# A change to a kernel

A Trainium2 kernel in Tile for eight cores. Each change is traced through the code before it is run; then its result is given, and at the end why.

## The inputs

From the reference program:

~~~python
kernel_name = 'mk_seq_preln_d1_jaxref_r4_d73c2d'
_drawn_inputs = setup_float32
def setup_float32(seed: int=0):
    np.random.seed(seed)
    _w = jnp.asarray
    def _L0_attn_setup():
        import jax, jax.numpy as jnp
        import numpy as np
        D_MODEL = 256
        NUM_HEADS = 16
        B, S = (1, 1024)
        key = jax.random.key(0)
        kx, kq, kk, kv, ko = jax.random.split(key, 5)
        std = (1.0 / D_MODEL) ** 0.5
        def trunc(k):
            return std * jax.random.truncated_normal(k, -3.0, 3.0, (D_MODEL, D_MODEL), dtype=jnp.float32)
        return {'x': jax.random.normal(kx, (B, S, D_MODEL), dtype=jnp.float32), 'W_Q': trunc(kq), 'W_K': trunc(kk), 'W_V': trunc(kv), 'W_O': trunc(ko)}
    _L0_attn_in = _L0_attn_setup()
    def _L0_ffn_setup():
        import jax, jax.numpy as jnp
        import numpy as np
        HIDDEN = 256
        MOE_FF = 128
        SHARED_FF = 704
        NUM_EXPERTS = 16
        TOP_K = 2
        NORM_TOPK = True
        key = jax.random.key(0)
        ks = jax.random.split(key, 8)
        s = 0.02
        return {'layer_input': jax.random.normal(ks[0], (1, 512, HIDDEN), dtype=jnp.float32), 'gate_w': jax.random.normal(ks[1], (NUM_EXPERTS, HIDDEN), dtype=jnp.float32) * s, 'w_gate_up': jax.random.normal(ks[2], (NUM_EXPERTS, HIDDEN, 2 * MOE_FF), dtype=jnp.float32) * s, 'w_down': jax.random.normal(ks[3], (NUM_EXPERTS, MOE_FF, HIDDEN), dtype=jnp.float32) * s, 'shared_w_gate': jax.random.normal(ks[4], (SHARED_FF, HIDDEN), dtype=jnp.float32) * s, 'shared_w_up': jax.random.normal(ks[5], (SHARED_FF, HIDDEN), dtype=jnp.float32) * s, 'shared_w_down': jax.random.normal(ks[6], (HIDDEN, SHARED_FF), dtype=jnp.float32) * s, 'shared_gate_w': jax.random.normal(ks[7], (1, HIDDEN), dtype=jnp.float32) * s}
    _L0_ffn_in = _L0_ffn_setup()
    _d = {'L0_attn_x': _L0_attn_in['x'], 'L0_attn_W_Q': _L0_attn_in['W_Q'], 'L0_attn_W_K': _L0_attn_in['W_K'], 'L0_attn_W_V': _L0_attn_in['W_V'], 'L0_attn_W_O': _L0_attn_in['W_O'], 'L0_ffn_gate_w': _L0_ffn_in['gate_w'], 'L0_ffn_w_gate_up': _L0_ffn_in['w_gate_up'], 'L0_ffn_w_down': _L0_ffn_in['w_down'], 'L0_ffn_shared_w_gate': _L0_ffn_in['shared_w_gate'], 'L0_ffn_shared_w_up': _L0_ffn_in['shared_w_up'], 'L0_ffn_shared_w_down': _L0_ffn_in['shared_w_down'], 'L0_ffn_shared_gate_w': _L0_ffn_in['shared_gate_w']}
    _x0 = _d['L0_attn_x']
    _d['L0_attn_x'] = jax.random.normal(jax.random.fold_in(jax.random.key(0), 1), (8, 512, 256), dtype=_x0.dtype)
    del _x0
    return _d
def setup_float32(seed=0):
    import zlib
    import numpy as np
    out = dict(_drawn_inputs(seed))
    spreads = {}
    factors = {'L0_ffn_gate_w': 7.261,
     'L0_ffn_w_gate_up': 6.734,
     'L0_ffn_w_down': 6.73,
     'L0_ffn_shared_w_gate': 4.117,
     'L0_ffn_shared_w_up': 4.06,
     'L0_ffn_shared_w_down': 4.078,
     'L0_ffn_shared_gate_w': 8.0}
    for name, (base, spread) in spreads.items():
        noise = np.random.default_rng([zlib.crc32(name.encode()), seed]).standard_normal(out[name].shape)
        drawn = base * np.exp(spread * noise) if base else spread * noise
        out[name] = jnp.asarray(drawn.astype(out[name].dtype))
    for name, factor in factors.items():
        out[name] = (out[name] * factor).astype(out[name].dtype)
    return out
def setup_inputs():
    return {k: jnp.asarray(v).astype(jnp.bfloat16) for k, v in setup_float32(0).items()}
~~~

## The kernel

This version passes the check below.

~~~python
from contextlib import ExitStack
import concourse.bass as bass
import concourse.tile as tile
from concourse import mybir
from concourse.masks import make_identity
BF = mybir.dt.bfloat16
HF = mybir.dt.float16
F32 = mybir.dt.float32
ALU = mybir.AluOpType
ACT = mybir.ActivationFunctionType
P = 128
S = 512
D = 256
NT = 4
H = 16
E = 16
FF = 704
FB = 6
EPS = 1e-5
DEN_MIN = 1e-20
DEN_MAX = 1e30
BIG = 3.0e38
SILU_FROM = 2
GUARD = 128
FLAG = (0, 16, 0, 0)
def input_shard_spec():
    return {"L0_attn_x": (("core_a", "core_b", "hbm"), None, None)}
class Kernel:
    def __init__(self, tc, ins, outs, ctx):
        self.tc, self.nc, self.ins, self.out = tc, tc.nc, ins, outs[0]
        self.kept = {}
        self.late = []
        self.redo = False
        self.pool = ctx.enter_context(tc.tile_pool(name="main", bufs=1))
        self.wk = ctx.enter_context(tc.tile_pool(name="work", bufs=2))
        self.dram = ctx.enter_context(tc.tile_pool(name="dram", bufs=1, space=bass.MemoryType.DRAM))
        self.ps = ctx.enter_context(tc.tile_pool(name="ps", bufs=1, space=bass.MemoryType.PSUM))
    def sb(self, shape, dt, name):
        if name not in self.kept:
            self.kept[name] = self.pool.tile(shape, dt, name=name)
        return self.kept[name]
    def gu(self, shape, dt):
        return self.ps.tile(shape, dt, name="gu", bufs=2)
    def one(self, shape, dt):
        return self.ps.tile(shape, dt, name="acc", bufs=1)
    def sc(self, shape, dt):
        return self.ps.tile(shape, dt, name="sc", bufs=4)
    def load(self):
        nc, ins, sb = self.nc, self.ins, self.sb
        self.wkT = sb([P, 2, H, 32], BF, "wkT")
        self.wqT = sb([P, 2, H, 32], BF, "wqT")
        nc.vector.memset(self.wkT[:], 0.0)
        nc.vector.memset(self.wqT[:], 0.0)
        self.x = sb([P, NT, D], BF, "x")
        x = ins["L0_attn_x"][0].rearrange("(i p) d -> p i d", p=P)
        nc.sync.dma_start(out=self.x[:, 0:1], in_=x[:, 0:1])
        self.wraw = {}
        for k, eng in (("K", nc.scalar), ("Q", nc.sync), ("V", nc.sync), ("O", nc.sync)):
            if k == "V":
                nc.sync.dma_start(out=self.x[:, 1:], in_=x[:, 1:])
            t = sb([P, 2, D], BF, "w" + k)
            eng.dma_start(out=t[:], in_=ins["L0_attn_W_" + k].rearrange("(t p) d -> p t d", p=P))
            self.wraw[k] = t
        self.gw = sb([32, D], BF, "gw")
        nc.vector.memset(self.gw[:], 0.0)
        nc.sync.dma_start(out=self.gw[0:E, :], in_=ins["L0_ffn_gate_w"][:, :])
        nc.sync.dma_start(out=self.gw[E : E + 1, :], in_=ins["L0_ffn_shared_gate_w"][:, :])
        self.sgT = sb([P, 2, FB * P], BF, "sgT")
        self.suT = sb([P, 2, FB * P], BF, "suT")
        for t, k in ((self.sgT, "L0_ffn_shared_w_gate"), (self.suT, "L0_ffn_shared_w_up")):
            for dk in range(2):
                nc.sync.dma_start_transpose(out=t[:, dk, 0:FF], in_=ins[k][:, dk * P : (dk + 1) * P])
        self.sdr = sb([P, 2, FF], BF, "sdr")
        nc.sync.dma_start(out=self.sdr[:], in_=ins["L0_ffn_shared_w_down"].rearrange("(t p) f -> p t f", p=P))
        self.wgu = sb([P, E, 2, 256], BF, "wgu")
        self.wdn = sb([P, E, D], BF, "wdn")
        for q in range(4):
            for e in range(4 * q, 4 * q + 4, 2):
                nc.sync.dma_start(
                    out=self.wgu[:, e : e + 2],
                    in_=ins["L0_ffn_w_gate_up"][e : e + 2].rearrange("e (k p) f -> p e k f", p=P),
                )
            nc.sync.dma_start(
                out=self.wdn[:, 4 * q : 4 * q + 4],
                in_=ins["L0_ffn_w_down"][4 * q : 4 * q + 4].rearrange("e f d -> f e d"),
            )
    def warm(self, n):
        nc = self.nc
        if not hasattr(self, "z"):
            self.z = self.sb([P, 256], BF, "warm")
            nc.vector.memset(self.z[:], 0.0)
        pm = self.ps.tile([P, D], F32, name="acc", bufs=1)
        for _ in range(n):
            nc.tensor.matmul(pm[:], lhsT=self.z[:, 0:P], rhs=self.z[:], start=True, stop=True)
    def constants(self):
        nc, sb = self.nc, self.sb
        self.ident = sb([P, P], BF, "ident")
        make_identity(nc, self.ident[:])
        self.idh = sb([P, P], HF, "idh")
        nc.vector.tensor_copy(self.idh[:], self.ident[:])
        nc.vector.memset(sb([P, 1], BF, "one")[:], 1.0)
        self.mhalf = sb([P, NT], F32, "mhalf")
        nc.vector.memset(self.mhalf[:], -0.5)
        self.eps = sb([P, NT], F32, "eps")
        nc.vector.memset(self.eps[:], EPS)
        self.wvT = sb([P, 2, D], BF, "wvT")
        self.woT = sb([P, 2, D], BF, "woT")
        self.qT = [sb([P, 4, P], HF, f"qT{t}") for t in range(NT)]
        self.kT = [sb([P, 4, P], HF, f"kT{t}") for t in range(NT)]
        self.stat = [None] * NT
        self.xn = sb([P, NT, D], HF, "xn")
    def more_constants(self):
        nc, sb = self.nc, self.sb
        self.vaug = sb([P, NT, H, 17], HF, "vaug")
        self.causal = sb([P, P], BF, "causal")
        nc.gpsimd.memset(self.causal[:], 1.0)
        nc.gpsimd.affine_select(
            out=self.causal[:], in_=self.causal[:], pattern=[[1, P]],
            compare_op=ALU.is_ge, fill=0.0, base=0, channel_multiplier=-1,
        )
        nc.gpsimd.memset(self.vaug[:, :, :, 16:17], 1.0)
        nc.gpsimd.memset(sb([P, D + FLAG[1]], BF, "ob_1")[:], 0.0)
        self.sdT = sb([P, FB, D], BF, "sdT")
        for t in (self.sgT, self.suT):
            nc.gpsimd.memset(t[:, :, FF:], 0.0)
        nc.gpsimd.memset(self.sdT[64:P, FB - 1, :], 0.0)
        self.rep = [sb([P, 8], F32, f"rep{p}") for p in range(NT)]
        for p in range(NT):
            nc.gpsimd.memset(self.rep[p][:], BIG)
    def stats(self, x, n, tag):
        nc = self.nc
        st = self.wk.tile([P, n, 6], F32, name=tag + "st")
        mv = self.wk.tile([P, n, 2], F32, name=tag + "mv")
        rs = self.wk.tile([P, n], F32, name=tag + "rs")
        for i in range(n):
            nc.vector.bn_stats(out=st[:, i, :], in_=x[:, i, :])
        for i in range(n):
            nc.vector.bn_aggr(out=mv[:, i, :], in_=st[:, i, :])
        nc.gpsimd.tensor_tensor(out=rs[:], in0=mv[:, :, 1], in1=self.eps[:, 0:n], op=ALU.add)
        nc.gpsimd.tensor_tensor(out=rs[:], in0=rs[:], in1=self.mhalf[:, 0:n], op=ALU.pow)
        return mv, rs
    def transposes(self, pt, pieces, ident=None):
        ident = ident or self.ident
        for i, src in pieces:
            r, c = src.shape
            self.nc.tensor.transpose(pt[0:c, i, 0:r], src, ident[0:r, 0:r])
    def ln1(self, lo, hi):
        mv, rs = self.stats(self.x[:, lo:hi], hi - lo, f"ln1{lo}")
        for i in range(lo, hi):
            self.stat[i] = (mv[:, i - lo, 0:1], rs[:, i - lo : i - lo + 1])
    def norm1(self, t):
        self.nc.vector.tensor_scalar(
            out=self.xn[:, t, :], in0=self.x[:, t, :], scalar1=self.stat[t][0], scalar2=self.stat[t][1],
            op0=ALU.subtract, op1=ALU.mult,
        )
    def qkv_weights(self, k, alloc):
        nc, w = self.nc, self.wraw[k]
        pt = alloc([P, 8, P], BF)
        self.transposes(pt, [(2 * dk + o, w[:, o, dk * P : (dk + 1) * P]) for dk in range(2) for o in range(2)])
        yield
        if k in "QK":
            dst = self.wqT if k == "Q" else self.wkT
            for dk in range(2):
                (nc.vector.tensor_copy if k == "Q" else nc.scalar.copy)(
                    dst[:, dk, :, 0:16], pt[:, 2 * dk : 2 * dk + 2, :].rearrange("p t (h e) -> p (t h) e", e=16)
                )
        else:
            dst = self.wvT if k == "V" else self.woT
            copy = nc.scalar.copy
            copy(dst[:].rearrange("p a b -> p (a b)"), pt[:, 0:4, :].rearrange("p a b -> p (a b)"))
        yield
    def qkv(self, t):
        nc, xn = self.nc, self.xn
        pt = (self.one if t == 1 else self.sc)([P, 8, P], HF)
        self.transposes(pt, [(dk, xn[:, t, dk * P : (dk + 1) * P]) for dk in range(2)], self.idh)
        yield
        xnT = self.wk.tile([P, 2, P], HF, name="xnT", bufs=4)
        (nc.scalar.copy if t >= 2 else nc.vector.tensor_copy)(xnT[:], pt[:, 0:2, :])
        yield
        for wT, dst in ((self.wkT, self.kT), (self.wqT, self.qT)):
            pm = self.sc([P, 4, P], F32)
            for g in range(4):
                for dk in range(2):
                    nc.tensor.matmul(
                        pm[:, g, :], lhsT=wT[:, dk, 4 * g : 4 * g + 4, :].rearrange("p h e -> p (h e)"),
                        rhs=xnT[:, dk, :], start=dk == 0, stop=dk == 1,
                    )
            if dst is self.qT or t == 1:
                nc.scalar.copy(dst[t][:], pm[:])
            else:
                nc.vector.tensor_copy(dst[t][:], pm[:])
        pm = (self.sc if t else self.gu)([P, S], F32)
        for dk in range(2):
            nc.tensor.matmul(
                pm[:, 0:D], lhsT=xnT[:, dk, :], rhs=self.wvT[:, dk, :], start=dk == 0, stop=dk == 1,
            )
        nc.scalar.copy(self.vaug[:, t, :, 0:16], pm[:, 0:D].rearrange("p (h e) -> p h e", e=16))
        yield
    def gate_weights(self):
        nc = self.nc
        self.gwT = self.sb([P, 2, 32], BF, "gwT")
        pt = self.gu([P, 8, P], BF)
        self.transposes(pt, [(dk, self.gw[:, dk * P : (dk + 1) * P]) for dk in range(2)])
        yield
        nc.vector.tensor_copy(self.gwT[:], pt[:, 0:2, 0:32])
        yield
    def down_weights(self, f0):
        nc = self.nc
        pt = (self.sc if f0 else self.gu)([P, 8, P], BF)
        self.transposes(
            pt,
            [
                ((f - f0) * 2 + t, self.sdr[:, t, f * P : f * P + (P if f < 5 else 64)])
                for f in range(f0, f0 + 3) for t in range(2)
            ],
        )
        yield
        n = 3 if f0 == 0 else 2
        nc.vector.tensor_copy(
            self.sdT[:, f0 : f0 + n, :].rearrange("p f d -> p (f d)"),
            pt[:, 0 : 2 * n, :].rearrange("p a b -> p (a b)"),
        )
        if f0:
            nc.vector.tensor_copy(self.sdT[0:64, 5, :], pt[0:64, 4:6, :].rearrange("p a b -> p (a b)"))
        yield
    GS = (4, 2, 1, 1)
    def scores(self, p, m):
        nc = self.nc
        nb, gs = p + 1, self.GS[p]
        scs = [self.sc([P, gs, nb, P], F32) for _ in range(4)]
        for gi in range(gs):
            for kt in range(nb):
                for j in range(4):
                    r = slice(32 * j, 32 * j + 32)
                    nc.tensor.matmul(
                        scs[j][:, gi, kt, :], lhsT=self.kT[kt][r, m * gs + gi, :], rhs=self.qT[p][r, m * gs + gi, :],
                        start=True, stop=True,
                    )
        self.pr[p, m] = self.wk.tile([P, 4, gs, nb, P], BF, name="pr", bufs=3)
        self.scs = scs
    def exps(self, p, m, js):
        nc, pr, gs = self.nc, self.pr[p, m], self.GS[p]
        for j in js:
            nc.scalar.activation(out=pr[:, j], in_=self.scs[j][:], func=ACT.Exp, scale=0.25)
            if p == 0 and not self.redo:
                nc.vector.tensor_tensor(
                    out=pr[:, j, :, p, :], in0=pr[:, j, :, p, :],
                    in1=self.causal[:].unsqueeze(1).to_broadcast([P, gs, P]), op=ALU.mult,
                )
    def mask(self, p, m, j):
        pr = self.pr[p, m]
        self.nc.gpsimd.affine_select(
            out=pr[:, j : j + 2, :, p, :], in_=pr[:, j : j + 2, :, p, :], pattern=[[0, 2], [0, self.GS[p]], [1, P]],
            compare_op=ALU.is_ge, fill=0.0, base=0, channel_multiplier=-1,
        )
    def new_py(self, p):
        bank = self.ps.tile([P, S], F32, name="py", bufs=1)
        self.py[p] = bank[:, 0 : H * 17].rearrange("p (h e) -> p h e", e=17)
        self.rest[p] = bank[:, H * 17 :]
    def values(self, p, m):
        nc = self.nc
        nb, gs = p + 1, self.GS[p]
        if m == 0 and p < 2:
            self.new_py(p)
        py = self.py[p]
        pr = self.pr[p, m]
        for j in range(4):
            for gi in range(gs):
                h = 4 * (m * gs + gi) + j
                for kt in range(nb):
                    nc.tensor.matmul(
                        py[:, h, :], lhsT=pr[:, j, gi, kt, :], rhs=self.vaug[:, kt, h, :],
                        start=m == 0 and j == 0 and gi == 0 and kt == 0, stop=kt == nb - 1, skip_group_check=True,
                    )
    def safe(self, p, py):
        nc = self.nc
        ok = self.wk.tile([P, H], F32, name="ok")
        nc.vector.tensor_scalar(out=ok[:], in0=py[:, :, 16], scalar1=DEN_MAX, scalar2=None, op0=ALU.is_le)
        nc.vector.scalar_tensor_tensor(
            out=self.sb([P, NT, H], BF, "flags")[:, p, :], in0=py[:, :, 16], scalar=DEN_MIN, in1=ok[:],
            op0=ALU.is_ge, op1=ALU.mult,
        )
    def count_safe(self, every):
        nc = self.nc
        pf = self.sc([1, 8], F32)
        nc.tensor.matmul(pf[:], lhsT=self.sb([P, 1], BF, "one")[:], rhs=every[:, :, D], start=True, stop=True)
        yield
        self.count = self.sb([1, 1], mybir.dt.int32, "count")
        nc.vector.tensor_reduce(out=self.count[:], in_=pf[:], axis=mybir.AxisListType.X, op=ALU.min)
        yield
    def subtract_max(self):
        nc, wk = self.nc, self.wk
        kb = self.sb([P, 4], F32, "kb")
        kc = self.sb([P, 1], F32, "kc")
        nc.gpsimd.memset(kb[:], 0.0)
        nc.gpsimd.affine_select(
            out=kb[:], in_=kb[:], pattern=[[-32, 4]], compare_op=ALU.not_equal, fill=64.0, base=-16,
            channel_multiplier=1,
        )
        nc.vector.tensor_reduce(out=kc[:], in_=kb[:], axis=mybir.AxisListType.X, op=ALU.add)
        fut = self.sb([P, P], F32, "future")
        nc.gpsimd.memset(fut[:], 0.0)
        nc.gpsimd.affine_select(
            out=fut[:], in_=fut[:], pattern=[[-1, P]], compare_op=ALU.is_ge, fill=-BIG, base=0, channel_multiplier=1,
        )
        for p in range(NT):
            nb = p + 1
            mm = wk.tile([P, 4, 4, 32], HF, name="mm")
            nc.vector.memset(mm[:], 0.0)
            for g in range(4):
                for j in range(4):
                    r = slice(32 * j, 32 * j + 32)
                    sc = self.sc([P, nb, P], F32)
                    for kt in range(nb):
                        nc.tensor.matmul(
                            sc[:, kt, :], lhsT=self.qT[p][r, g, :], rhs=self.kT[kt][r, g, :], start=True, stop=True
                        )
                    dg = wk.tile([P, P], F32, name="dg")
                    mx = wk.tile([P, 2], F32, name="mx")
                    nc.vector.tensor_tensor(out=dg[:], in0=sc[:, p, :], in1=fut[:], op=ALU.add)
                    nc.vector.tensor_reduce(out=mx[:, 0:1], in_=dg[:], axis=mybir.AxisListType.X, op=ALU.max)
                    if p:
                        nc.vector.tensor_reduce(
                            out=mx[:, 1:2], in_=sc[:, 0:p, :], axis=mybir.AxisListType.XY, op=ALU.max
                        )
                        nc.vector.tensor_tensor(out=mx[:, 0:1], in0=mx[:, 0:1], in1=mx[:, 1:2], op=ALU.max)
                    nc.vector.tensor_scalar(
                        out=mm[:, g, j, 16:17], in0=mx[:, 0:1], scalar1=-1.0 / 64, scalar2=None, op0=ALU.mult
                    )
            pt = self.sc([P, 4, P], HF)
            self.transposes(
                pt, [(g, mm[:, g].rearrange("p a b -> p (a b)")) for g in range(4)], self.idh
            )
            nc.vector.tensor_tensor(out=self.qT[p][:], in0=self.qT[p][:], in1=pt[:], op=ALU.add)
        for t in range(NT):
            nc.vector.tensor_scalar(
                out=self.kT[t][:], in0=self.kT[t][:], scalar1=kc[:], scalar2=None, op0=ALU.add
            )
    def once_more(self, send, store):
        self.redo, inc = True, 0
        self.subtract_max()
        for p in range(NT):
            for m in range(4 // self.GS[p]):
                self.scores(p, m)
                self.exps(p, m, range(4))
                self.mask(p, m, 0)
                self.mask(p, m, 2)
                self.values(p, m)
            for _ in self.chain(p):
                pass
            for u in range(len(self.UNITS)):
                self.gate(p, u)
                self.up(p, u)
                self.flush()
                self.down(p, u, 0)
                self.down(p, u, 1)
            inc += send(p)
        store(inc)
        self.redo = False
    def chain(self, p):
        nc, wk = self.nc, self.wk
        py = self.py[p]
        alloc = self.one if p == 0 else self.sc
        rd = wk.tile([P, H], F32, name="rd")
        nc.vector.reciprocal(out=rd[:], in_=py[:, :, 16])
        yn = wk.tile([P, H, 16], HF, name="yn")
        nc.vector.tensor_tensor(
            out=yn[:], in0=py[:, :, 0:16], in1=rd[:].unsqueeze(2).to_broadcast([P, H, 16]), op=ALU.mult
        )
        if not self.redo and p < NT - 1:
            self.safe(p, py)
        if p in (1, 2):
            self.new_py(p + 1)
        yield
        def small(n, dt):
            if p not in (1, 2):
                return alloc([P, n], dt)[:]
            rest = self.rest[p + 1]
            return rest[:, 0:n] if dt == F32 else rest[:, 0 : n // 2].bitcast(dt)
        yf = yn[:].rearrange("p h e -> p (h e)")
        pt = small(2 * P, HF).rearrange("p (a b) -> p a b", b=P)
        self.transposes(pt, [(dk, yf[:, dk * P : (dk + 1) * P]) for dk in range(2)], self.idh)
        yield
        yT = wk.tile([P, 2, P], HF, name="yT")
        nc.vector.tensor_copy(yT[:], pt)
        yield
        po = alloc([P, D], F32)
        for g in range(2):
            nc.tensor.matmul(po[:], lhsT=yT[:, g, :], rhs=self.woT[:, g, :], start=g == 0, stop=g == 1)
        yield
        x1 = self.sb([P, 1, D], F32, f"x1_{p}")
        nc.vector.tensor_tensor(out=x1[:, 0, :], in0=po[:], in1=self.x[:, p, :], op=ALU.add)
        mv, rs = self.stats(x1, 1, "ln2")
        yield
        xh = wk.tile([P, D], HF, name="xh")
        nc.vector.tensor_scalar(
            out=xh[:], in0=x1[:, 0, :], scalar1=mv[:, 0, 0:1], scalar2=rs[:, 0:1], op0=ALU.subtract, op1=ALU.mult
        )
        yield
        pt = small(2 * P, HF).rearrange("p (a b) -> p a b", b=P)
        self.transposes(pt, [(dk, xh[:, dk * P : (dk + 1) * P]) for dk in range(2)], self.idh)
        yield
        xT = self.sb([P, 2, P], HF, f"xT_{p}")
        nc.vector.tensor_copy(xT[:], pt)
        w2 = self.sb([P, 2], F32, f"w2_{p}")
        cB = self.sb([P, E, P], BF, f"cB_{p}")
        self.st[p] = (x1, xT, w2, cB)
        yield
        pl = small(32, F32)
        for i in range(2):
            nc.tensor.matmul(pl, lhsT=xT[:, i, :], rhs=self.gwT[:, i, :], start=i == 0, stop=i == 1)
        yield
        lg = wk.tile([P, 32], F32, name="lg")
        top = wk.tile([P, 8], F32, name="top")
        mr = wk.tile([P, E], F32, name="mr")
        th = wk.tile([P, 2], F32, name="th")
        tn = wk.tile([P, 1], F32, name="tn")
        m1 = wk.tile([P, E], F32, name="m1")
        cb = wk.tile([P, E], BF, name="cb")
        f = 0.5 if p < SILU_FROM else 1.0
        nc.vector.tensor_copy(lg[:], pl)
        nc.vector.max(out=top[:], in_=lg[:, 0:E])
        nc.vector.tensor_tensor(out=lg[:, E + 1 : E + 2], in0=top[:, 1:2], in1=top[:, 0:1], op=ALU.subtract)
        nc.scalar.activation(out=th[:], in_=lg[:, E : E + 2], func=ACT.Tanh, scale=0.5)
        nc.vector.tensor_copy(self.rep[p][:, 0:2], top[:, 0:2])
        nc.vector.match_replace(out=mr[:], in_to_replace=self.rep[p][:], in_values=lg[:, 0:E], imm_value=-BIG)
        yield
        nc.vector.tensor_scalar(
            out=w2[:], in0=th[:], scalar1=0.5 * f, scalar2=0.5 * f, op0=ALU.mult, op1=ALU.add
        )
        nc.vector.tensor_scalar(out=tn[:], in0=th[:, 1:2], scalar1=-f, scalar2=None, op0=ALU.mult)
        nc.vector.tensor_scalar(
            out=mr[:], in0=mr[:], scalar1=-BIG, scalar2=w2[:, 1:2], op0=ALU.is_equal, op1=ALU.mult
        )
        nc.vector.tensor_scalar(
            out=m1[:], in0=lg[:, 0:E], scalar1=top[:, 0:1], scalar2=tn[:, 0:1], op0=ALU.is_equal, op1=ALU.mult
        )
        nc.vector.tensor_tensor(out=cb[:], in0=mr[:], in1=m1[:], op=ALU.add)
        yield
        if p == 0:
            pb = self.sc([P, 4, P], F32)
            for e in range(4):
                nc.tensor.matmul(
                    pb[:, e, :], lhsT=cb[:, e : e + 1].to_broadcast([P, P]), rhs=self.ident[:], start=True, stop=True
                )
            nc.scalar.copy(cB[:, 0:4, :], pb[:])
        e0 = 0 if p else 4
        pc = small(P, BF).unsqueeze(1)
        self.transposes(pc, [(0, cb[:])])
        yield
        cT = wk.tile([E, P], BF, name="cT")
        nc.vector.tensor_copy(cT[:], pc[0:E, 0, :])
        if f"cd_{p}" not in self.kept:
            self.kept[f"cd_{p}"] = self.dram.tile([E, P], BF, name=f"cd_{p}")
        cd = self.kept[f"cd_{p}"]
        dma = nc.scalar if self.redo else nc.sync
        dma.dma_start(out=cd[:], in_=cT[:])
        dma.dma_start(out=cB[:, e0:], in_=cd[e0:].partition_broadcast(P))
        yield
    UNITS = [("s", 0, 3), ("s", 3, 3)] + [("e", e, 4) for e in range(0, E, 4)]
    def up_mm(self, p, u, gi, part=None):
        kind, b, n = self.UNITS[u]
        xT = self.st[p][1]
        ps = (self.sc if p >= SILU_FROM and u % 2 else self.gu)([P, 4, P], F32)
        for i in part or range(n):
            for dk in range(2):
                if kind == "s":
                    w = (self.sgT, self.suT)[gi][:, dk, (b + i) * P : (b + i + 1) * P]
                else:
                    w = self.wgu[:, b + i, dk, gi * P : (gi + 1) * P]
                self.nc.tensor.matmul(ps[:, i, :], lhsT=w, rhs=xT[:, dk, :], start=dk == 0, stop=dk == 1)
        return ps
    def gate(self, p, u):
        kind, b, n = self.UNITS[u]
        g = self.up_mm(p, u, 0)
        t = self.wk.tile([P, 4, P], BF, name="t", bufs=4)
        if p < SILU_FROM:
            tg = self.wk.tile([P, 4, P], HF, name="tg", bufs=2)
            self.nc.scalar.activation(out=tg[:, 0:n], in_=g[:, 0:n], func=ACT.Tanh, scale=0.5)
            self.nc.vector.scalar_tensor_tensor(
                out=t[:, 0:n], in0=tg[:, 0:n], scalar=1.0, in1=g[:, 0:n], op0=ALU.add, op1=ALU.mult
            )
        else:
            self.nc.scalar.activation(out=t[:, 0:n], in_=g[:, 0:n], func=ACT.Silu)
        if kind == "e" and p >= SILU_FROM:
            tc = self.wk.tile([P, 4, P], BF, name="tc", bufs=3)
            self.nc.vector.tensor_tensor(out=tc[:], in0=t[:], in1=self.st[p][3][:, b : b + 4, :], op=ALU.mult)
            t = tc
        self.t[p, u] = t
    def up(self, p, u):
        nc = self.nc
        kind, b, n = self.UNITS[u]
        t = self.t[p, u]
        if p == NT - 1 and u == len(self.UNITS) - 1:
            self.h[p, u] = h = [self.wk.tile([P, 2, P], BF, name=f"h{i}", bufs=1) for i in range(2)]
            for i in range(2):
                ups = self.up_mm(p, u, 1, range(2 * i, 2 * i + 2))
                nc.vector.tensor_tensor(
                    out=h[i][:], in0=ups[:, 2 * i : 2 * i + 2], in1=t[:, 2 * i : 2 * i + 2], op=ALU.mult
                )
            return
        ups = self.up_mm(p, u, 1)
        h = self.wk.tile([P, 4, P], BF, name="h", bufs=4)
        self.h[p, u] = h
        if kind == "s" or p >= SILU_FROM:
            nc.vector.tensor_tensor(out=h[:, 0:n], in0=ups[:, 0:n], in1=t[:, 0:n], op=ALU.mult)
            return
        cu = self.wk.tile([P, 4, P], BF, name="cu", bufs=3)
        nc.vector.tensor_tensor(out=cu[:], in0=ups[:], in1=self.st[p][3][:, b : b + 4, :], op=ALU.mult)
        self.late.append((h, t, cu))
    def flush(self):
        for h, t, cu in self.late:
            for i in (0, 2):
                self.nc.gpsimd.tensor_tensor(
                    out=h[:, i : i + 2], in0=t[:, i : i + 2], in1=cu[:, i : i + 2], op=ALU.mult
                )
        self.late = []
    def down(self, p, u, half):
        nc, wk = self.nc, self.wk
        x1, xT, w2, cB = self.st[p]
        kind, b, m = self.UNITS[u]
        h = self.h[p, u]
        if b == 0 and half == 0:
            self.acc = self.ps.tile([P, D], F32, name="py" if p >= 2 and kind == "s" and not self.redo else "acc", bufs=1)
        acc = self.acc
        n = FB if kind == "s" else E
        for i in (range(0, 2), range(2, m))[half]:
            wd = self.sdT[:, b + i, :] if kind == "s" else self.wdn[:, b + i, :]
            hi = h[i // 2][:, i % 2, :] if isinstance(h, list) else h[:, i, :]
            nc.tensor.matmul(acc[:], lhsT=hi, rhs=wd, start=b + i == 0, stop=b + i == n - 1)
        if half == 1 and kind == "s" and b + m == FB:
            self.r = self.sb([P, D], F32, f"r{p % 2}")
            nc.vector.scalar_tensor_tensor(
                out=self.r[:], in0=acc[:], scalar=w2[:, 0:1], in1=x1[:, 0, :], op0=ALU.mult, op1=ALU.add
            )
        if half == 1 and kind == "e" and b + m == E:
            ob = self.ob[p] = self.sb([P, D + FLAG[p]], BF, f"ob_{p}")
            nc.vector.tensor_tensor(out=ob[:, 0:D], in0=acc[:], in1=self.r[:], op=ALU.add)
def kernel(tc, ins, outs):
    nc = tc.nc
    with ExitStack() as ctx:
        k = Kernel(tc, ins, outs, ctx)
        k.py, k.rest, k.st, k.ob, k.pr, k.h, k.t = {}, {}, {}, {}, {}, {}, {}
        every = [k.sb([P, 8, D + FLAG[p % NT]], BF, f"every_{p}") for p in range(2 * NT)]
        ctx.enter_context(tc.manual_schedule())
        k.warm(13)
        k.load()
        k.constants()
        k.ln1(0, 1)
        k.norm1(0)
        k.more_constants()
        gens = {}
        def go(name):
            if name not in gens:
                kind, i = name[:-1], name[-1]
                gens[name] = {
                    "w": lambda: k.qkv_weights(i, k.sc if i == "V" else k.gu),
                    "q": lambda: k.qkv(int(i)),
                    "gw": lambda: k.gate_weights(),
                    "sd": lambda: k.down_weights(3 * int(i)),
                    "c": lambda: k.chain(int(i)),
                    "k": lambda: k.count_safe(every[1]),
                }[kind]()
            next(gens[name])
        def do(text):
            for w in text.split():
                if w == "W":
                    k.warm(4)
                elif w[0] == "l":
                    k.ln1(int(w[1]), (2, NT)[int(w[1]) - 1])
                elif w == "S":
                    k.safe(3, k.py[3])
                elif w == "F":
                    fl = k.sb([P, D + FLAG[1]], BF, "ob_1")
                    nc.vector.tensor_reduce(
                        out=fl[:, D : D + 1], in_=k.sb([P, NT, H], BF, "flags")[:], axis=mybir.AxisListType.XY, op=ALU.min
                    )
                elif w[0] in "ABEMn":
                    {
                        "A": k.scores,
                        "B": k.values,
                        "E": lambda p, m, j=None: k.exps(p, m, range(4) if j is None else (j, j + 1)),
                        "M": k.mask,
                        "n": k.norm1,
                    }[w[0]](*(int(i) for i in w[1:]))
                else:
                    go(w)
        def parts(p):
            return ((0, P),) if p < NT - 1 else ((0, P // 2), (P // 2, P))
        incs = {}
        def send(p):
            for lo, hi in parts(p):
                incs[p, lo] = cc.remote_dma_broadcast_einops(
                    every[p][lo:hi], k.ob[p][lo:hi], remote_sem=cc.sems[p + (lo > 0)], repeat="R p f -> S p R f"
                )
        def store(p):
            for lo, hi in parts(p):
                cc.wait_inc(cc.sems[p + (lo > 0)], incs[p, lo], acquire=[every[p][lo:hi]])
                nc.sync.dma_start(
                    out=k.out[:, p * P + lo : p * P + hi, :].rearrange("r p d -> p r d"), in_=every[p][lo:hi, :, 0:D]
                )
        def send_again(p):
            return cc.remote_dma_broadcast_einops(
                every[NT + p][:], k.ob[p][:], remote_sem=cc.sems[NT + 1], repeat="R p f -> S p R f"
            )
        def store_again(inc):
            cc.wait_inc(cc.sems[NT + 1], inc, acquire=[every[NT + p][:] for p in range(NT)])
            for p in range(NT):
                nc.scalar.dma_start(
                    out=k.out[:, p * P : (p + 1) * P, :].rearrange("r p d -> p r d"), in_=every[NT + p][:, :, 0:D]
                )
        do("wK wQ q0 wK q0 wQ l1 wV wV q0 gw0 gw0 n1 l2 A00 q1 q1 E00 q1 B00 wO wO c0 A10 E10 c0 c0")
        do("c0 M100 c0 M102 A11 E11 sd0 c0 c0 B10 c0 sd0 c0 n2 n3 M110 M112")
        NU = 6
        N = 2 * NU * NT
        LAG = 4
        pre, mid, side = ({n: [] for n in range(N + LAG)} for _ in range(3))
        side[0] += ["q2", "q3", "q2", "q3", "c0", "B11"]
        pre[1] += ["c0"]
        side[1] += ["sd1", "sd1", "q2"]
        side[2] += ["c0"]
        pre[3] += ["c0"]
        side[3] += ["q3"]
        for p, halves in ((2, (4, 6, 8, 10)), (3, (12, 14, 18, 20))):
            for m, n in enumerate(halves):
                side[n] += [f"A{p}{m}", f"E{p}{m}0"]
                pre[n + 1] += [f"E{p}{m}2", f"M{p}{m}0", f"M{p}{m}2"]
                side[n + 3].append(f"B{p}{m}")
        for p, when in (
            (1, "p2 s3 p4 s5 p6 m7 s8 p9 s9 p10 s10 s12 s12"),
            (2, "p14 s15 p16 s17 p18 m19 m20 m20 s20 p21 p22 m23 m23"),
            (3, "p24 m25 m25 s25 p26 m27 m29 m29 s29 p30 s30 m33 m33"),
        ):
            for w in when.split():
                {"p": pre, "s": side, "m": mid}[w[0]][int(w[1:])].append(f"c{p}")
        pre[24].append("S")
        pre[25].append("F")
        side[42].append("k0")
        pre[43].append("k0")
        downs = [[] for _ in range(N + LAG)]
        for i in range(N):
            downs[i + 4 if i < 36 else max(i + LAG, 35 + 4)].append(i)
        sent = []
        for n in range(N + LAG):
            if n == 8:
                cc = ctx.enter_context(
                    tc.collective(replica_groups=[list(range(8))], shared_outs=[e[:] for e in every], sems=NT + 2)
                )
            k.flush()
            do(" ".join(pre[n]))
            for i in downs[n]:
                p, u = divmod(i // 2, NU)
                k.down(p, u, i % 2)
                if u == NU - 1 and i % 2:
                    send(p)
                    sent.append((n, p))
            if sent and (n >= sent[0][0] + 6 or n == N + LAG - 1):
                store(sent.pop(0)[1])
            do(" ".join(mid[n]))
            if n < N:
                i = {N - 3: N - 2, N - 2: N - 3}.get(n, n)
                p, u = divmod(i // 2, NU)
                (k.up if i % 2 else k.gate)(p, u)
            do(" ".join(side[n]))
        count = nc.values_load(
            k.count[0:1, 0:1], min_val=0, max_val=P, skip_runtime_bounds_check_because="a count of partitions, only compared"
        )
        with tc.If(count < GUARD):
            k.once_more(send_again, store_again)
~~~

## The check

Each version is built for the chip and then run in the instruction-level simulator with its race detector on. The run must end, and the outputs must be finite and agree with the reference within bounds. A version can fail by a data race, a semaphore race, a deadlock, NaN or inf, wrong values, a read of memory that it has not written, or a refusal by the build. The simulator fills memory that was never written with NaN and refuses most reads of bytes that still belong to an earlier tile. Tile gives a tile its slot at its first write; tiles of one tag take their slots in the order in which the code first writes them, while other ready work may be reordered; a deadlock over slots is found when the kernel is built.

## Change 1, to the kernel above

~~~diff
--- before.py
+++ after.py
@@ -101,8 +101,6 @@
         nc.vector.memset(sb([P, 1], BF, "one")[:], 1.0)
         self.mhalf = sb([P, NT], F32, "mhalf")
         nc.vector.memset(self.mhalf[:], -0.5)
-        self.eps = sb([P, NT], F32, "eps")
-        nc.vector.memset(self.eps[:], EPS)
         self.wvT = sb([P, 2, D], BF, "wvT")
         self.woT = sb([P, 2, D], BF, "woT")
         self.qT = [sb([P, 4, P], HF, f"qT{t}") for t in range(NT)]
@@ -136,7 +134,7 @@
             nc.vector.bn_stats(out=st[:, i, :], in_=x[:, i, :])
         for i in range(n):
             nc.vector.bn_aggr(out=mv[:, i, :], in_=st[:, i, :])
-        nc.gpsimd.tensor_tensor(out=rs[:], in0=mv[:, :, 1], in1=self.eps[:, 0:n], op=ALU.add)
+        nc.vector.tensor_scalar(out=rs[:], in0=mv[:, :, 1], scalar1=EPS, scalar2=None, op0=ALU.add)
         nc.gpsimd.tensor_tensor(out=rs[:], in0=rs[:], in1=self.mhalf[:, 0:n], op=ALU.pow)
         return mv, rs
     def transposes(self, pt, pieces, ident=None):
@@ -149,7 +147,7 @@
         for i in range(lo, hi):
             self.stat[i] = (mv[:, i - lo, 0:1], rs[:, i - lo : i - lo + 1])
     def norm1(self, t):
-        self.nc.vector.tensor_scalar(
+        (self.nc.gpsimd if t >= 2 else self.nc.vector).tensor_scalar(
             out=self.xn[:, t, :], in0=self.x[:, t, :], scalar1=self.stat[t][0], scalar2=self.stat[t][1],
             op0=ALU.subtract, op1=ALU.mult,
         )
@@ -171,30 +169,39 @@
         yield
     def qkv(self, t):
         nc, xn = self.nc, self.xn
-        pt = (self.one if t == 1 else self.sc)([P, 8, P], HF)
+        early = self.gu if t >= 2 else self.sc
+        pt = (self.one if t == 1 else early)([P, 8, P], HF)
         self.transposes(pt, [(dk, xn[:, t, dk * P : (dk + 1) * P]) for dk in range(2)], self.idh)
         yield
         xnT = self.wk.tile([P, 2, P], HF, name="xnT", bufs=4)
-        (nc.scalar.copy if t >= 2 else nc.vector.tensor_copy)(xnT[:], pt[:, 0:2, :])
+        nc.vector.tensor_copy(xnT[:], pt[:, 0:2, :])
         yield
         for wT, dst in ((self.wkT, self.kT), (self.wqT, self.qT)):
-            pm = self.sc([P, 4, P], F32)
+            pm = (self.sc if t == 3 and dst is self.qT else early)([P, 4, P], F32)
             for g in range(4):
                 for dk in range(2):
                     nc.tensor.matmul(
                         pm[:, g, :], lhsT=wT[:, dk, 4 * g : 4 * g + 4, :].rearrange("p h e -> p (h e)"),
                         rhs=xnT[:, dk, :], start=dk == 0, stop=dk == 1,
                     )
-            if dst is self.qT or t == 1:
+            if t >= 2:
+                yield
+            if t == 2 or (dst is self.kT and t != 1):
+                nc.vector.tensor_copy(dst[t][:], pm[:])
+            else:
                 nc.scalar.copy(dst[t][:], pm[:])
-            else:
-                nc.vector.tensor_copy(dst[t][:], pm[:])
-        pm = (self.sc if t else self.gu)([P, S], F32)
+            if t >= 2:
+                yield
+        pm = (self.gu if t in (0, 2) else self.sc)([P, S], F32)
         for dk in range(2):
             nc.tensor.matmul(
                 pm[:, 0:D], lhsT=xnT[:, dk, :], rhs=self.wvT[:, dk, :], start=dk == 0, stop=dk == 1,
             )
-        nc.scalar.copy(self.vaug[:, t, :, 0:16], pm[:, 0:D].rearrange("p (h e) -> p h e", e=16))
+        if t >= 2:
+            yield
+        (nc.vector.tensor_copy if t == 2 else nc.scalar.copy)(
+            self.vaug[:, t, :, 0:16], pm[:, 0:D].rearrange("p (h e) -> p h e", e=16)
+        )
         yield
     def gate_weights(self):
         nc = self.nc
@@ -206,7 +213,7 @@
         yield
     def down_weights(self, f0):
         nc = self.nc
-        pt = (self.sc if f0 else self.gu)([P, 8, P], BF)
+        pt = self.sc([P, 8, P], BF)
         self.transposes(
             pt,
             [
@@ -367,7 +374,7 @@
         nc.vector.tensor_tensor(
             out=yn[:], in0=py[:, :, 0:16], in1=rd[:].unsqueeze(2).to_broadcast([P, H, 16]), op=ALU.mult
         )
-        if not self.redo and p < NT - 1:
+        if not self.redo and p in (1, 2):
             self.safe(p, py)
         if p in (1, 2):
             self.new_py(p + 1)
@@ -383,6 +390,8 @@
         yield
         yT = wk.tile([P, 2, P], HF, name="yT")
         nc.vector.tensor_copy(yT[:], pt)
+        if not self.redo and p == 0:
+            self.safe(p, py)
         yield
         po = alloc([P, D], F32)
         for g in range(2):
@@ -609,18 +618,19 @@
                 nc.scalar.dma_start(
                     out=k.out[:, p * P : (p + 1) * P, :].rearrange("r p d -> p r d"), in_=every[NT + p][:, :, 0:D]
                 )
-        do("wK wQ q0 wK q0 wQ l1 wV wV q0 gw0 gw0 n1 l2 A00 q1 q1 E00 q1 B00 wO wO c0 A10 E10 c0 c0")
-        do("c0 M100 c0 M102 A11 E11 sd0 c0 c0 B10 c0 sd0 c0 n2 n3 M110 M112")
+        do("wK wQ q0 wK q0 wQ l1 wV wV q0 gw0 gw0 n1 l2 A00 q1 q1 E00 q1 n2 n3 q2 q2 B00 q2 wO wO c0 q2 c0 c0 q2 q2")
+        do("A10 E10 c0 M100 c0 q2 q2 M102 A11 E11 q3 q3 c0 c0 q3 q3 B10 c0 c0 M110 M112")
         NU = 6
         N = 2 * NU * NT
         LAG = 4
         pre, mid, side = ({n: [] for n in range(N + LAG)} for _ in range(3))
-        side[0] += ["q2", "q3", "q2", "q3", "c0", "B11"]
+        side[0] += ["sd0", "c0", "B11"]
         pre[1] += ["c0"]
-        side[1] += ["sd1", "sd1", "q2"]
+        side[1] += ["sd1", "sd1", "q3", "q3"]
         side[2] += ["c0"]
+        pre[2].append("sd0")
         pre[3] += ["c0"]
-        side[3] += ["q3"]
+        side[3] += ["q3", "q3"]
         for p, halves in ((2, (4, 6, 8, 10)), (3, (12, 14, 18, 20))):
             for m, n in enumerate(halves):
                 side[n] += [f"A{p}{m}", f"E{p}{m}0"]
~~~

### Trace

1. Hunks in order.
- `constants`: the `eps` tile and its memset go (16 bytes per partition).
- `stats`: the add moves from gpsimd with `self.eps` to a vector `tensor_scalar` with immediate `EPS`.
- `norm1`: t = 2, 3 go to gpsimd.
- `qkv`: for t >= 2 the PSUM tags change (`gu` mostly), copies change engine, and more yields appear.
- `down_weights`: both halves use tag `sc`.
- `chain`: `safe(0)` moves from step 1 to after the `yT` copy.
- The two `do` texts and `side`/`pre` lists for n = 0..3 are rearranged.

2. Does anything still read `self.eps`? The only reader was the replaced line in `stats`. The new one is `out=rs[:], in0=mv[:, :, 1], scalar1=EPS, scalar2=None, op0=ALU.add`: shapes [P,n] on both sides, fp32, SBUF. It has the same form as the `tn` line with one immediate. `rs` is then read by gpsimd `pow` with `self.mhalf[:, 0:n]`, whose tile and memset stay. The vector-to-gpsimd dependency runs through the tile `rs`, so it is tracked. `once_more` reaches `stats` through `chain` and has no other need of `eps`.

3. Is `norm1` legal on gpsimd? Its operands are `xn`, `x`, and two [P,1] fp32 slices of `mv` and `rs`, all SBUF. The Trainium skill's PSUM page bars GpSimd from PSUM, and none of these is in PSUM. `stat[2]` and `stat[3]` come from "l2", that is `ln1(2, 4)`, which stands before "n2 n3" in the new text. The tags `ln12mv` and `ln12rs` have one tile each, so they are not recycled before the read. Each core handles its own partitions, and the `rs` producer and reader on gpsimd stay in the same partitions.

4. Do the generator steps match the calls? For t >= 2 the yields are: transposes 1, `xnT` 2, K matmuls 3, K copy 4, Q matmuls 5, Q copy 6, V matmuls 7, V copy 8.
- q2 calls: first text "q2 q2", "q2", "q2", "q2 q2" = 6; second text "q2 q2" = 8.
- q3 calls: "q3 q3" and "q3 q3" = 4, `side[1]` two = 6, `side[3]` two = 8.
- q0 and q1 keep three yields and three calls.
- c0: 3 + 6 + `side[0]`, `pre[1]`, `side[2]`, `pre[3]` = 13. `chain` has 13 yields (rd/yn, pt, yT, po, x1, xh, pt, xT, pl, top, cb, pc, DMA).
- sd0: `side[0]` and `pre[2]`; sd1: twice in `side[1]`.
No call runs past a last yield, and none is left unfinished.

5. Can `gu` (two banks) deadlock? First writes in order: wK, wQ, V0, gw, then pt2 (q2 step 1), K2 (step 3), wO, Q2, V2, pt3, K3, then gate(0,0).
- pt2's reader, the vector `xnT` copy, is emitted at step 2, before K2.
- wO needs pt2's or gw's bank; both have been read by emitted vector copies.
- Q2 (after "wO wO c0 q2 c0 c0") needs a bank; K2's copy was step 4, already emitted.
- V2 comes after the Q2 copy and after wO's scalar copy.
- pt3, K3 follow the copies of Q2 and V2; gate(0,0) at n = 0 follows K3's copy in step 4 of q3.
Every earlier tile two back has all its readers ahead of the new first write, so no reader lies behind the tensor write that waits.

6. Can `sc` (four banks) deadlock? Order from A00 on: A00's four, q1's K, Q, V after E00, A10's four, A11's four after E10, then sd0 in `side[0]`, sd1 and Q3 in `side[1]`, pb in `side[2]` (c0's 12th step), V3 in `side[3]`, A20's four in `side[4]`.
- A11 is read by E11 before sd0.
- sd0 is the one held longest: written at n = 0, copied in `pre[2]`. While it is held only sd1 and Q3 enter: three tiles.
- pb makes four with sd0 already copied; V3 takes a bank freed by sd0 or sd1.
- A20 needs all four; copies of sd1, Q3, pb and V3 are all emitted earlier.
Thus the sc chain closes on `pre[2].append("sd0")`.

7. `acc` and `py`. `acc` holds warm, q1's pt, then chain 0's pieces, each read one step later; pc is read in `pre[3]`, and the first `down` is at n = 4. Does moving `safe(0)` read a recycled `py`? It is emitted in the third c0, at the end of the first text. `new_py(1)` comes with B10 in the second text. The tensor engine's B10 write therefore waits on reads already in the vector queue. The local `py` is still `self.py[0]`. `safe` gives its vector op one PSUM input plus `ok` in SBUF. For p = 1, 2 `safe` stays before `new_py(p + 1)`; p = 3 keeps "S".

8. Are data ready in order? `qT[2]`, `kT[2]` finish in the second text; `kT[3]`, `qT[3]` in n = 0/1; A20 is at n = 4 and A30 at n = 12. `vaug[:, 2]` is written before B20 in `side[7]`, `vaug[:, 3]` in `side[3]`; the ones in column 16 come from the gpsimd memset. B10 needs M100 and M102, both before it; B11 in `side[0]` follows M110 and M112. `woT` is written by "wO wO" before chain 0's po step. `sdT` is written in `side[1]` and `pre[2]`, and `down(0,0,0)` is at n = 4. `pre[2]` now reads "sd0 c1", since c1 is appended later; c1's first step needs only `py[1]`.

9. Is there a cross-engine cycle from n2/n3? Gpsimd waits on vector stats, which wait on the x load; q2's transposes wait on gpsimd; B00 follows on the tensor queue. Nothing in the gpsimd path up to n3 depends on those tensor instructions. The masks M100 and later come after n3. No loop.

10. Values and banks. The copies on vector from PSUM carry the same dtypes (fp16 `xnT`, fp32 to fp16 `kT`, `qT`, `vaug`). The four groups of a K or Q tile each run start then stop before the next, so the zero-region clearing noted in the Trainium skill's PSUM page harms no open sum. The V matmul has its own bank. `xnT` has four buffers for four tiles, so none is reused.

11. Weighing: no fault was found. The riskiest new access is sd0's tile held in `sc` across two slots, beside sd1 and Q3; `pre[2].append("sd0")` closes it, since the copy precedes pb and V3. The next is the late `safe(0)` read of `py`, closed by the third "c0" standing before "B10". The remaining risk is the builder's acceptance of gpsimd `tensor_scalar`, for which the printed lines give no objection. The forecast is a pass.

Verdict before the run: it passes the check (chance of passing: 90 in 100).

### Result

The version passed the check.

## Why change 1 passed

A near version read memory that it had not written, or went out of bounds:

~~~text
concourse.bass_interp.WorkerFailure: Worker process crashed during simulation: 1 (exit code 1), 2 (exit code 1), 3 (exit code 1), 4 (exit code 1), 5 (exit code 1), 6 (exit code 1), 7 (exit code 1), 8 (exit code 1)
Worker 1 raised RuntimeError: Attempt to read data for sbuf tensor sdT_209 (id: 49) accessed memory that's uninitialized
(The other workers' errors are in this exception's `raised`, and on stderr.)
~~~

From that version to this one:

~~~diff
--- before.py
+++ after.py
@@ -214,5 +214,5 @@
     def down_weights(self, f0):
         nc = self.nc
-        pt = (self.sc if f0 else self.gu)([P, 8, P], BF)
+        pt = self.sc([P, 8, P], BF)
         self.transposes(
             pt,
@@ -625,8 +625,9 @@
         LAG = 4
         pre, mid, side = ({n: [] for n in range(N + LAG)} for _ in range(3))
-        side[0] += ["c0", "B11"]
+        side[0] += ["sd0", "c0", "B11"]
         pre[1] += ["c0"]
         side[1] += ["sd1", "sd1", "q3", "q3"]
         side[2] += ["c0"]
+        pre[2].append("sd0")
         pre[3] += ["c0"]
         side[3] += ["q3", "q3"]
~~~

Moving the down-weight work out of the opening text could most easily have lost it: the new opening text contains no `sd0` at all. `side[0] += ["sd0", "c0", "B11"]` issues its transposes and `pre[2].append("sd0")` its copy, which fills `sdT` blocks 0 to 2. `down(0,0,0)` first reads block 0 at n = 4, and `do(" ".join(pre[n]))` precedes the downs in each slot, so the copy stands two slots ahead.

The near version has neither entry. There `down_weights(0)` never runs; `sd1` fills blocks 3, 4 and the lower half of 5, and a memset the rest of 5. Blocks 0 to 2 stay unwritten, and the simulator reports `sdT_209` as uninitialized. The reading instruction is not named; likely it is the matmul of `down(0,0,0)` with `rhs=wd`.

The deciding rule is the check's: most reads of memory never written fail, the one reported here among them. The code shows which calls write those bytes. The change of `pt` to `self.sc` does not cause the near fault, since the near version never makes that call with f0 = 0. The tile held in `sc` from n = 0 to `pre[2]` meets only sd1 and Q3 there, within four banks.

The trace in hindsight. Step 8 decided it: `sdT` is written in side[1] and pre[2], before the reads at n = 4, and step 4 counts both sd0 calls.

Step 5, "wO needs pt2's or gw's bank": K2 is first written before wO and takes the other bank, so wO takes pt2's; no deadlock follows.

Step 8, "`qT[2]`, `kT[2]` finish in the second text", is false: `kT[2]` is copied by the fourth q2 call and `qT[2]` by the sixth, both in the first opening text; only the V copy into `vaug[:, 2]` falls in the second. Both precede A20.

Step 8, "`kT[3]`, `qT[3]` in n = 0/1": `kT[3]` is copied by the fourth q3 call, in the second opening text, and `qT[3]` at n = 1. Both precede A30.

The pass settles the doubt in step 11 over gpsimd `tensor_scalar` for the build and simulator; the chip was not run.

To carry over. When a change moves generator steps between schedule lists, count the calls of each named generator against its yields and confirm that the call which writes a tile precedes the first slot that reads it.
